# A change to a kernel

A Trainium2 kernel in raw Bass. Each change is traced through the code before it is run; then its result is given, and at the end why.

## The inputs

From the reference program:

~~~python
kernel_name = 'mk_adj_preln_d2_adj_512_bb5bd6'
~~~

The reference program's inputs, by name, type and shape:

~~~text
x: float32 [64, 256, 512]
adj: float32 [64, 256, 256]
L0_gnn_Wq_w: float32 [512, 512]
L0_gnn_Wq_b: float32 [512]
L0_gnn_Wk_w: float32 [512, 512]
L0_gnn_Wk_b: float32 [512]
L0_gnn_Wv_w: float32 [512, 512]
L0_gnn_Wv_b: float32 [512]
L1_gnn_W: float32 [512, 512]
L1_gnn_b: float32 [512]
~~~

## The kernel

This version passes the check below. Parts that the changes do not touch are left out, as marked.

~~~python
import concourse.bass as bass
from concourse import mybir
from contextlib import ExitStack
B, N, D = 64, 256, 512
P = 128
NT = N // P
DC = D // P
HD = D // 2
EPS = 1e-5
def gnn_program(nc, x, adj, wq, bq, wk, bk, wv, bv, w, b, out):
    fp32, f32r = mybir.dt.float32, mybir.dt.float32r
    ALU, ACT, AX = mybir.AluOpType, mybir.ActivationFunctionType, mybir.AxisListType
    ctx = ExitStack()
    with ctx:
        def sb(name, shape, dt=fp32):
            return ctx.enter_context(nc.sbuf_tensor(name, shape, dt))
        def sem(name):
            return ctx.enter_context(nc.semaphore(name))
# ... lines 19 to 21 left out
        with nc.sbuf_tensor("wt", [P, 7, 2, HD + 2], fp32) as wt:
            pass
        wt_lo, wt_hi = sb("wt_lo", [P, 7, 2, HD + 2], f32r), sb("wt_hi", [P, 7, 2, HD + 2], f32r)
        c_cols = sb("c_cols", [P, 4, 2, 2])
# ... lines 26 to 30 left out
        ones = sb("ones", [P, P])
        minus_half = sb("minus_half", [P, NT])
        bq_col, bk_col = sb("bq_col", [P, DC]), sb("bk_col", [P, DC])
        c_part, u_part, bb_part, bb_out = sb("c_part", [P, D]), sb("u_part", [P, D]), sb("bb_part", [P, 1]), sb("bb_out", [P, DC])
        x_in = sb("x_in", [P, NT, D])
        adj_in = sb("adj_in", [P, NT, N])
# ... lines 37 to 42 left out
        h_blocks, ht = sb("h_blocks", [P, DC, N]), sb("ht", [P, DC, N])
        ht_hi, ht_lo = sb("ht_hi", [P, DC, N], f32r), sb("ht_lo", [P, DC, N], f32r)
        with nc.sbuf_tensor("ht_sum", [P, 4, 2, P], fp32) as ht_sum:
# ... lines 46 to 52 left out
        with nc.sbuf_tensor("v", [P, NT, 2, HD + 2], fp32) as v:
# ... lines 54 to 67 left out
        adj_kept, unused_a = sb("adj_kept", [P, NT, N]), sb("unused_a", [P, NT, N])
        x_sum, neg_mean, x_square = sb("x_sum", [P, NT]), sb("neg_mean", [P, NT]), sb("x_square", [P, NT])
        st_1, mv_1 = sb("st_1", [P, NT, 6]), sb("mv_1", [P, NT, 2])
        ve_x, ve_1 = sb("ve_x", [P, NT]), sb("ve_1", [P, NT])
        rs_x, rs_1 = sb("rs_x", [P, NT]), sb("rs_1", [P, NT])
# ... lines 73 to 75 left out
        rsum, rsum1 = sb("rsum", [P, NT]), sb("rsum1", [P, NT])
        dn, d = dn_wide[:, 0:NT], sb("d", [P, NT])
        rinv = sb("rinv", [P, NT])
        s_sum, sd = sb("s_sum", [P, NT]), sb("sd", [P, NT])
        ps = ctx.enter_context(nc.psum_tensor("ps", [P, 8, 512], fp32))
        G, Z, HT, O1 = 0, 2, 2, 4
        O = (6, 2)
        VA, VB, VC, VD = 4, 5, 6, 7
        W_BANKS = (0, 1, 4, 5)
        WV_BANKS = (6, 7, 2, 3)
        U_BANK = 6
        WARM_BANK = 7
        B11, T3, B21, B22, T1, T2, T4 = range(7)
        S1, S2, S3, S4 = range(4)
        V1, V2, V3, V4, V5, V6, V7 = range(7)
# ... lines 91 to 94 left out
        m_done, wvt_done, wvt_kept = sem("m_done"), sem("wvt_done"), sems("wvt_kept")
        m_hi_ready, m_lo_ready = sem("m_hi_ready"), sem("m_lo_ready")
        t_ready, wt_hi_ready, wt_lo_ready = sem("t_ready"), sem("wt_hi_ready"), sem("wt_lo_ready")
        c_cols_ready, c_cols_done = sem("c_cols_ready"), sem("c_cols_done")
# ... lines 99 to 101 left out
        x_loaded, adj_loaded, stored = sem("x_loaded"), sem("adj_loaded"), sem("stored")
        xb_loaded, h_stored, h_blocks_loaded = sem("xb_loaded"), sem("h_stored"), sem("h_blocks_loaded")
        ht_ready = sems("ht_ready")
        x_sum_ready, neg_mean_ready, x_square_ready = sem("x_sum_ready"), sem("neg_mean_ready"), sem("x_square_ready")
        ve_x_done, rs_x_done, ln_x_ready = sem("ve_x_done"), sem("rs_x_done"), sem("ln_x_ready")
# ... lines 107 to 109 left out
        h_ready = sems("h_ready")
        rsum_ready, rsum1_ready, dn_ready, d_ready = (
            sem("rsum_ready"), sem("rsum1_ready"), sem("dn_ready"), sem("d_ready"))
        blocks_loaded, adjt_ready = sem("blocks_loaded"), sem("adjt_ready")
        dn_turned_ready, dn_stored, dn_row_loaded = sem("dn_turned_ready"), sem("dn_stored"), sem("dn_row_loaded")
        ht_done, ht_hi_ready, ht_lo_ready = sems("ht_done"), sems("ht_hi_ready"), sems("ht_lo_ready")
        vk_ready = sems("vk_ready")
        g_done, g_hi_ready, g_lo_ready = sems("g_done"), sems("g_hi_ready"), sems("g_lo_ready")
        v_done, v_hi_ready, v_lo_ready = sems("v_done", 7), sems("v_hi_ready", 3), sems("v_lo_ready", 3)
# ... lines 119 to 130 left out
        s_sum_ready, sd_ready, x1b_ready = sem("s_sum_ready"), sem("sd_ready"), sems("x1b_ready")
        o1_done, y_ready = sems("o1_done"), sems("y_ready")
        block = ctx.enter_context(nc.Block())
        def load_blocks(sp, graph):
            rows = graph.rearrange("(i r t q j) -> q r t i j", i=N // 32, r=32, t=NT, q=P // 32, j=32)
# ... lines 136 to 145 left out
        def steps(eng, step):
            step(0, prev=False, main=False, ahead=True)
            step(1, prev=False, main=True, ahead=True)
            step(2, prev=True, main=True, ahead=True, older=False)
            with eng.Fori(3, B - 1) as this:
                step(this, prev=True, main=True, ahead=True)
            step(B - 1, prev=True, main=True, ahead=True, second=False)
            step(B, prev=True, main=True, ahead=False, second=False)
            step(B + 1, prev=True, main=False, ahead=False, second=False)
        @block.sync
        def _(sp):
            for o in range(DC):
                sp.dma_start(wk_in[:, o, :], wk[o * P:(o + 1) * P, :]).then_inc(wqk_loaded[o], 16)
            sp.dma_start(x_in[:], x[0].rearrange("(t p) d -> p t d", p=P)).then_inc(x_loaded, 16)
            sp.dma_start(wv_in[:], wv.rearrange("(c p) d -> p c d", p=P)).then_inc(wv_loaded, 16)
            sp.dma_start(adj_in[:], adj[0].rearrange("(t p) n -> p t n", p=P)).then_inc(adj_loaded, 16)
            sp.dma_start(xb[:], x[0].rearrange("(t p) d -> p t d", p=P)).then_inc(xb_loaded, 16)
# ... lines 163 to 168 stand in the diff
                    sp.wait_ge(rsum_ready, this)
                    sp.dma_start(adj_in[:], adj_next.rearrange("(t p n) -> p t n", p=P, n=N)).then_inc(adj_loaded, 16)
                if prev and ahead:
                    sp.wait_ge(h_ready[0], this + 1)
                    sp.wait_ge(h_ready[1], this + 1)
                    if older:
                        sp.wait_ge(h_blocks_loaded, (this - 2) * (16 * P // 32))
                    sp.dma_start(h_dram.rearrange("(t p) d -> p t d", p=P), h[:]).then_inc(h_stored, 16)
                if prev and ahead:
                    sp.wait_ge(h_stored, (this - 1) * 16)
# ... lines 179 to 195 stand in the diff
                        sp.wait_ge(dn_row_loaded, (this - 1) * 16)
                    for t in range(NT):
# ... lines 198 to 201 left out
                    sp.dma_start(dn_row[:], dn_dram.rearrange("t q c -> (t q c)").partition_broadcast(P)).then_inc(
                        dn_row_loaded, 16)
# ... lines 204 to 209 stand in the diff
                        sp.dma_start(out[this - 2, t * P:(t + 1) * P, :], y[:, t, :]).then_inc(stored, 16)
            steps(sp, step)
            sp.wait_ge(stored, B * 16 * NT)
        @block.gpsimd
        def _(pool):
            pool.memset(dn_wide[:], 0.0)
            pool.memset(ident[:], 0.0)
            pool.memset(minus_half[:], -0.5).then_inc(ident_zero, 1)
            pool.wait_ge(ident_zero, 1)
            pool.affine_select(out=ident[:], in_=ident[:], compare_op=ALU.not_equal, fill=1.0,
# ... lines 220 to 225 stand in the diff
                pool.wait_ge(ht_ready[1], this)
                pool.tensor_tensor(ht_sum[:, S1], a21, a22, ALU.add).then_inc(ht_sum_ready, 1)
                pool.tensor_tensor(ht_sum[:, S3], a11, a21, ALU.subtract).then_inc(ht_sum_ready, 1)
                pool.wait_ge(ht_sum_ready, 4 * this - 3)
                pool.tensor_tensor(ht_sum[:, S2], ht_sum[:, S1], a11, ALU.subtract).then_inc(ht_sum_ready, 1)
                pool.wait_ge(ht_sum_ready, 4 * this - 1)
                pool.tensor_tensor(ht_sum[:, S4], a12, ht_sum[:, S2], ALU.subtract).then_inc(ht_sum_ready, 1)
            def ht_sums_low(this):
                pool.wait_ge(ht_sum_ready, 4 * this)
                for k in range(2):
                    pair = slice(2 * k, 2 * k + 2)
                    pool.wait_ge(ht_sum_hi_ready, 2 * this - 1 + k)
                    pool.tensor_tensor(ht_sum_lo[:, pair], ht_sum[:, pair], ht_sum_hi[:, pair].bitcast(fp32),
                                       ALU.subtract).then_inc(ht_sum_lo_ready, 1)
            def step(this, prev, main, ahead, older=True, second=True):
                if prev:
                    pool.wait_ge(adjt_ready, this - 1)
                    pool.wait_ge(p_ready[1], this - 1)
                    if main:
                        pool.wait_ge(ht_lo_ready[1], this)
                    for t in range(NT):
# ... lines 247 to 258 stand in the diff
                    if prev:
                        pool.wait_ge(d_ready, this - 1)
                        pool.wait_ge(dn_turned_ready, this - 1)
                    pool.wait_ge(rsum_ready, this)
                    pool.tensor_tensor(rsum1[:], rsum[:], ones[:, 0:NT], ALU.add).then_inc(rsum1_ready, 1)
# ... lines 264 to 279 stand in the diff
                    pool.wait_ge(xb_loaded, this * 16)
# ... lines 281 to 289 stand in the diff
            act.dma_start(bq_col[:], bq.rearrange("(c p) -> p c", p=P),
                          allow_slow_non_contiguous=True).then_inc(columns_loaded, 16)
# ... lines 292 to 297 left out
            def m_high():
                for c in range(DC):
                    act.wait_ge(m_done, c + 1)
                    act.activation(m_hi[:, c, :], ps[:, W_BANKS[c], :], ACT.Copy).then_inc(m_hi_ready, 1)
            def wvt_keep():
                for c in range(2, DC):
                    act.wait_ge(wvt_done, c + 1)
# ... lines 305 to 310 stand in the diff
                    elif block in (B21, B22):
                        act.wait_ge(wvt_kept[1], 2)
# ... lines 313 to 321 stand in the diff
            def keep_p1(this):
                act.wait_ge(v_done[V1], this)
                act.activation(v_p1[:], ps[:, VA, 0:HD + 2], ACT.Copy).then_inc(v_p1_ready, 1)
            def keep_p5(this):
                act.wait_ge(v_done[V5], this)
                act.activation(v_p5[:], ps[:, VC, 0:HD], ACT.Copy).then_inc(v_p5_ready, 1)
            def ht_sums_high(this):
                for k in range(2):
                    pair = slice(2 * k, 2 * k + 2)
                    act.wait_ge(ht_sum_ready, 4 * this - 1 + k)
                    act.activation(ht_sum_hi[:, pair], ht_sum[:, pair], ACT.Copy).then_inc(ht_sum_hi_ready, 1)
            def g_high(j, this):
                act.wait_ge(g_done[j], this)
                for m in range(2 * j, 2 * j + 2):
                    last = act.activation(g_hi[:, m, :], ps[:, G + j, m % 2 * N:m % 2 * N + N],
                                          ACT.Identity, bias=u_col[:, m:m + 1])
                last.then_inc(g_hi_ready[j], 1)
            def layer_norm_x(this, prev, older):
                act.wait_ge(ln_x_ready, this + 1)
                if prev and older:
                    act.wait_ge(h_stored, (this - 2) * 16)
                for t in range(NT):
                    act.activation(h[:, t, :], x_in[:, t, :], ACT.Relu, scale=rs_x[:, t:t + 1],
                                   bias=nb_x[:, t:t + 1]).then_inc(h_ready[t], 1)
            def x_sums(graph):
                act.wait_ge(x_loaded, graph * 16)
                for t in range(NT):
                    last = act.activation(unused_x[:, t, :], x_in[:, t, :], ACT.Copy, accum_out=x_sum[:, t:t + 1])
                last.then_inc(x_sum_ready, 1)
            def x_squares(graph):
                act.wait_ge(neg_mean_ready, graph)
                for t in range(NT):
# ... lines 354 to 365 stand in the diff
                    hat_high(this - 1)
                if main:
# ... lines 368 to 376 left out
                                       bias=nb_1[:, t:t + 1]).then_inc(h1_ready[t], 1)
                if main:
# ... lines 379 to 396 stand in the diff
                                       ht[:, 2 * j:2 * j + 2, :].rearrange("p c n -> p (c n)"),
                                       ACT.Copy).then_inc(ht_hi_ready[j], 1)
                    m_high()
# ... lines 400 to 407 stand in the diff
                        act.activation(z_hi[:, 2 * j:2 * j + 2, :].rearrange("p c n -> p (c n)"),
                                       ps[:, Z + j, :], ACT.Copy).then_inc(z_hi_ready[j], 1)
                if main:
                    act.wait_ge(v21_ready, this)
# ... lines 412 to 423 stand in the diff
                if main and ahead:
                    for j in range(2):
                        if not prev:
                            act.wait_ge(ht_done[j], this + 1)
                            act.wait_ge(ht_sum_ready, 4 * this)
                            act.activation(ht[:, 2 * j:2 * j + 2, :].rearrange("p c n -> p (c n)"),
                                           ps[:, HT + j, :], ACT.Copy).then_inc(ht_ready[j], 1)
                        act.wait_ge(ht_ready[j], this + 1)
# ... lines 432 to 449 stand in the diff
            dve.memset(ones[:], 1.0).then_inc(consts_ready, 1)
            dve.wait_ge(consts_ready, 1)
            dve.tensor_copy(v_hi[:, :, 0, HD:HD + 2], ones[:, 0:2 * NT].rearrange("p (t a) -> p t a", t=NT))
            dve.tensor_scalar(v_lo[:, :, 0, HD:HD + 2], ones[:, 0:2 * NT].rearrange("p (t a) -> p t a", t=NT),
                              0.0, None, ALU.mult).then_inc(consts_ready, 1)
            dve.memset(c_cols[:], 0.0).then_inc(consts_ready, 1)
            dve.wait_ge(columns_loaded, 32)
            dve.tensor_tensor_reduce(out=bb_out[:], in0=bq_col[:], in1=bk_col[:], scale=1.0, scalar=0.0,
                                     op0=ALU.mult, op1=ALU.add, accum_out=bb_part[:]).then_inc(bb_part_ready, 1)
            for o in range(DC):
                dve.wait_ge(wqk_loaded[o], 32)
                if o == 0:
                    dve.tensor_scalar(c_part[:], wk_in[:, o, :], bq_col[:, o:o + 1], None, ALU.mult)
                    dve.tensor_scalar(u_part[:], wq_in[:, o, :], bk_col[:, o:o + 1], None,
                                      ALU.mult).then_inc(parts_ready, 1)
                else:
                    dve.wait_ge(parts_ready, o)
                    dve.scalar_tensor_tensor(c_part[:], wk_in[:, o, :], bq_col[:, o:o + 1], c_part[:],
                                             ALU.mult, ALU.add)
                    dve.scalar_tensor_tensor(u_part[:], wq_in[:, o, :], bk_col[:, o:o + 1], u_part[:],
                                             ALU.mult, ALU.add).then_inc(parts_ready, 1)
            def m_low():
                for c in range(DC):
                    dve.wait_ge(m_hi_ready, c + 1)
                    dve.tensor_tensor(m_lo[:, c, :], ps[:, W_BANKS[c], :], m_hi[:, c, :].bitcast(fp32),
                                      ALU.subtract).then_inc(m_lo_ready, 1)
            def bias_products():
                dve.wait_ge(u_done, 1)
                dve.tensor_copy(u_col[:], ps[:, U_BANK, 0:DC])
                dve.tensor_copy(bb_col[:], ps[:, U_BANK, DC:DC + 1]).then_inc(u_ready, 1)
                c0, c1 = ps[:, U_BANK, DC + 1:DC + 3], ps[:, U_BANK, DC + 3:DC + 5]
                dve.wait_ge(consts_ready, 3)
                dve.tensor_copy(c_cols[:, 0, :, 0], c0).then_inc(c_cols_done, 1)
                dve.tensor_copy(c_cols[:, 1, :, 0], c1)
                dve.tensor_copy(c_cols[:, 2, :, 0], c0)
                dve.wait_ge(c_cols_done, 1)
                dve.tensor_tensor(c_cols[:, 3, :, 0], c1, c_cols[:, 0, :, 0], ALU.subtract).then_inc(c_cols_ready, 1)
# ... lines 487 to 492 stand in the diff
                dve.tensor_tensor(half(T3), half(B22), half(T3), ALU.subtract).then_inc(t_ready, 1)
# ... lines 494 to 509 stand in the diff
            def g_low(j, this):
                dve.wait_ge(g_hi_ready[j], this)
                for m in range(2 * j, 2 * j + 2):
                    last = dve.scalar_tensor_tensor(
                        g_lo[:, m, :], ps[:, G + j, m % 2 * N:m % 2 * N + N], u_col[:, m:m + 1],
                        g_hi[:, m, :].bitcast(fp32), ALU.add, ALU.subtract)
                last.then_inc(g_lo_ready[j], 1)
            def value_u2(this):
                dve.wait_ge(v_done[V6], this)
                dve.wait_ge(v_p1_ready, this)
                dve.tensor_tensor(v_u2[:], ps[:, VB, 0:HD + 2], v_p1[:], ALU.add).then_inc(v_u2_ready, 1)
            def value_u3(this):
                dve.wait_ge(v_done[V7], this)
                dve.tensor_tensor(v_u3[:], ps[:, VB, 0:HD + 2], v_p1[:], ALU.add).then_inc(v_u3_ready, 1)
            def value_sums(this):
                dve.wait_ge(v_done[V4], this)
# ... lines 526 to 529 left out
                dve.wait_ge(v_done[V3], this)
# ... lines 531 to 534 left out
            def value_low(this):
                dve.wait_ge(v_hi_ready[0], this)
                dve.tensor_tensor(v_lo[:, 0, 0, 0:HD], ps[:, VA, 0:HD], v_hi[:, 0, 0, 0:HD].bitcast(fp32),
                                  ALU.subtract).then_inc(v_lo_ready[0], 1)
# ... lines 539 to 541 left out
                dve.tensor_tensor(v_lo[:, 0, 1, 0:HD], v[:, 0, 1, 0:HD], v_hi[:, 0, 1, 0:HD].bitcast(fp32),
                                  ALU.subtract).then_inc(v_lo_ready[1], 1)
            def value_low_lower(this):
                dve.wait_ge(v_hi_ready[2], this)
                dve.tensor_tensor(v_lo[:, 1, :, 0:HD], v[:, 1, :, 0:HD], v_hi[:, 1, :, 0:HD].bitcast(fp32),
                                  ALU.subtract).then_inc(v_lo_ready[2], 1)
            def x_mean(graph):
                dve.wait_ge(x_sum_ready, graph)
                dve.tensor_scalar(neg_mean[:], x_sum[:], -1.0 / D, None, ALU.mult).then_inc(neg_mean_ready, 1)
            def x_variance(graph):
                dve.wait_ge(x_square_ready, graph)
                dve.tensor_scalar(ve_x[:], x_square[:], 1.0 / D, EPS, ALU.mult, ALU.add).then_inc(ve_x_done, 1)
            def x_shift(graph):
                dve.wait_ge(rs_x_done, graph)
                dve.wait_ge(neg_mean_ready, graph)
                dve.tensor_tensor(nb_x[:], neg_mean[:], rs_x[:], ALU.mult).then_inc(ln_x_ready, 1)
            def transpose_h(this):
                dve.wait_ge(h_blocks_loaded, (this - 1) * (16 * P // 32))
                dve.wait_ge(ht_sum_ready, 4 * this)
                for j in range(2):
                    dve.wait_ge(ht_hi_ready[j], this)
                    dve.wait_ge(ht_lo_ready[j], this)
                    dve.transpose(ht[:, 2 * j:2 * j + 2, :].rearrange("p c n -> p (c n)"),
                                  h_blocks[:, 2 * j:2 * j + 2, :].rearrange("p c n -> p (c n)")).then_inc(ht_ready[j], 1)
# ... lines 566 to 572 left out
            def turn_dn(this, prev):
                dve.wait_ge(dn_ready, this)
# ... lines 575 to 577 left out
            def add_bias(t, this):
                dve.scalar_tensor_tensor(x1b[:, t, :], b_row[:], sd[:, t:t + 1], x1[:, t, :],
                                         ALU.mult, ALU.add).then_inc(x1b_ready[t], 1)
            def p_low(this):
                for t in range(NT):
                    dve.wait_ge(p_hi_ready[t], this)
                    dve.tensor_tensor(p_lo[:, t, :], p[:, t, :], p_hi[:, t, :].bitcast(fp32),
                                      ALU.subtract).then_inc(p_lo_ready[t], 1)
            def step(this, prev, main, ahead, older=True, second=True):
                if prev:
                    dve.wait_ge(xb_ready, this - 1)
                    for t in range(NT):
                        dve.wait_ge(o_done[t], this - 1)
                        dve.reciprocal(rinv[:, t:t + 1], ps[:, O[t], HD:HD + 1]).then_inc(rinv_ready[t], 1)
                        dve.wait_ge(rinv_ready[t], this - 1)
                        dve.scalar_tensor_tensor(halves(x1[:, t, :]), ps[:, O[t]:O[t] + 2, 0:HD], rinv[:, t:t + 1],
                                                 halves(xb[:, t, :]), ALU.mult, ALU.add).then_inc(x1_ready[t], 1)
                        dve.wait_ge(x1_ready[t], this - 1)
                        last = dve.bn_stats(st_1[:, t, :], x1[:, t, :])
                    last.then_inc(bn_1_done, 1)
                    if older:
                        dve.wait_ge(y_ready[1], this - 2)
                    dve.wait_ge(dn_ready, this - 1)
                    dve.wait_ge(bn_1_done, this - 1)
                    dve.tensor_scalar(d[:], dn[:], 1.0, None, ALU.mult).then_inc(d_ready, 1)
                    for t in range(NT):
                        last = dve.bn_aggr(mv_1[:, t, :], st_1[:, t, :])
                    last.then_inc(mv_1_done, 1)
                    dve.wait_ge(mv_1_done, this - 1)
                    dve.tensor_scalar(ve_1[:], mv_1[:, :, 1], EPS, None, ALU.add).then_inc(ve_1_done, 1)
                    if main:
                        transpose_adjacency(this, prev)
                    dve.wait_ge(d_ready, this - 1)
                    dve.wait_ge(rs_1_done, this - 1)
                    dve.tensor_tensor(sc_1[:], rs_1[:], d[:], ALU.mult).then_inc(sc_1_done, 1)
                    dve.wait_ge(sc_1_done, this - 1)
                    dve.scalar_tensor_tensor(nb_1[:], mv_1[:, :, 0], -1.0, sc_1[:], ALU.mult,
                                             ALU.mult).then_inc(ln_1_ready, 1)
# ... lines 616 to 619 left out
                    for t in range(NT):
                        dve.wait_ge(h1_ready[t], this - 1)
                        dve.tensor_tensor(h1_lo[:, t, :], h1[:, t, :], h1_hi[:, t, :].bitcast(fp32),
                                          ALU.subtract).then_inc(h1_lo_ready[t], 1)
# ... lines 624 to 635 left out
                if prev and ahead:
                    transpose_h(this)
                if ahead and not main:
                    x_mean(this + 1)
                    x_variance(this + 1)
                    x_shift(this + 1)
                    for j in range(2):
                        dve.wait_ge(ht_done[j], this + 1)
                        dve.tensor_copy(ht[:, 2 * j:2 * j + 2, :].rearrange("p c n -> p (c n)"),
                                        ps[:, HT + j, :]).then_inc(ht_ready[j], 1)
# ... lines 646 to 662 stand in the diff
                        dve.tensor_tensor(z_lo[:, 2 * j:2 * j + 2, :].rearrange("p c n -> p (c n)"),
                                          ps[:, Z + j, :],
                                          z_hi[:, 2 * j:2 * j + 2, :].rearrange("p c n -> p (c n)").bitcast(fp32),
# ... lines 666 to 675 stand in the diff
                    p_low(this)
                if main:
# ... lines 678 to 680 left out
                    for t in range(NT):
                        last = dve.tensor_tensor_reduce(
                            out=unused_a[:, t, :], in0=adj_kept[:, t, :], in1=dn_row[:], scale=1.0,
                            scalar=dn[:, t:t + 1], op0=ALU.mult, op1=ALU.add, accum_out=s_sum[:, t:t + 1])
                    last.then_inc(s_sum_ready, 1)
# ... lines 686 to 709 stand in the diff
                    for t in range(NT):
                        dve.wait_ge(o1_done[t], this - 1)
                        dve.wait_ge(x1b_ready[t], this - 1)
                        dve.scalar_tensor_tensor(y[:, t, :], ps[:, O1 + t, :], d[:, t:t + 1], x1b[:, t, :],
                                                 ALU.mult, ALU.add).then_inc(y_ready[t], 1)
            steps(dve, step)
        @block.tensor
        def _(pe):
# ... lines 718 to 726 left out
            def warm_up():
                pe.wait_ge(consts_ready, 1)
                for k in range(12):
                    pe.matmul(ps[:, WARM_BANK, 0:P], ones[:], ones[:], start=True, stop=True)
            def m_product(parts):
                for o in parts:
                    pe.wait_ge(wqk_loaded[o], 32)
                    for c in range(DC):
                        last = pe.matmul(ps[:, W_BANKS[c], :], wk_in[:, o, c * P:(c + 1) * P], wq_in[:, o, :],
                                         start=(o == 0), stop=(o == DC - 1))
                        if o == DC - 1:
                            last.then_inc(m_done, 1)
            def transpose_wv(parts):
                for c in parts:
                    for o in range(DC):
                        last = pe.transpose(ps[:, WV_BANKS[c], o * P:(o + 1) * P], wv_in[:, o, c * P:(c + 1) * P],
                                            ident[:])
                    last.then_inc(wvt_done, 1)
            def transpose_ht(this):
                pe.wait_ge(h_ready[0], this)
                pe.wait_ge(h_ready[1], this)
                for c in range(DC):
                    for t in range(NT):
                        last = pe.transpose(ps[:, HT + c // 2, c % 2 * N + t * P:c % 2 * N + (t + 1) * P],
                                            h[:, t, c * P:(c + 1) * P], ident[:])
                    if c % 2:
                        last.then_inc(ht_done[c // 2], 1)
            def bias_products():
                pe.wait_ge(parts_ready, DC)
                pe.wait_ge(bb_part_ready, 1)
                for m in range(DC):
                    pe.matmul(ps[:, U_BANK, m:m + 1], u_part[:, m * P:(m + 1) * P], ones[:, 0:1],
                              start=True, stop=True)
                pe.matmul(ps[:, U_BANK, DC:DC + 1], ones[:], bb_part[:], start=True, stop=True)
                for m in range(DC):
                    last = pe.matmul(ps[:, U_BANK, DC + 1 + m:DC + 2 + m], c_part[:, m * P:(m + 1) * P], ones[:, 0:1],
                                     start=True, stop=True)
                last.then_inc(u_done, 1)
            def value(k, bank, left, cols, block, width, first=True):
                product(ps[:, bank, 0:width], 2, left, cols,
                        (wt_hi[:, block, :, 0:width], wt_lo[:, block, :, 0:width]), first).then_inc(v_done[k], 1)
            def values(this, prev, older):
# ... lines 769 to 772 left out
                def weights_ready(k):
                    if not prev:
                        pe.wait_ge(wt_lo_ready, k)
                upper, lower, whole = slice(0, P), slice(P, 2 * P), slice(0, P)
# ... lines 777 to 795 stand in the diff
                    pe.wait_ge(ht_lo_ready[0], this)
                    pe.wait_ge(ht_lo_ready[1], this)
                    for m in range(DC):
                        cols = slice(m * P, (m + 1) * P)
                        last = product(ps[:, G + m // 2, m % 2 * N:m % 2 * N + N], DC,
                                       (m_hi, m_lo), cols, (ht_hi, ht_lo))
                        if m % 2:
                            last.then_inc(g_done[m // 2], 1)
                    values(this, prev, older)
                if prev:
                    pe.wait_ge(hat_lo_ready, this - 1)
                    pe.wait_ge(h1_lo_ready[1], this - 1)
                    for m in range(DC):
                        cols = slice(m * P, (m + 1) * P)
                        last = product(ps[:, Z + m // 2, m % 2 * N:m % 2 * N + N], NT,
                                       (h1_hi, h1_lo), cols, (hat_hi, hat_lo))
                        if m % 2:
                            last.then_inc(z_done[m // 2], 1)
                if main:
                    pe.wait_ge(g_lo_ready[1], this)
                    for t in range(NT):
                        cols = slice(t * P, (t + 1) * P)
                        product(ps[:, G + t, 0:N], DC,
                                (g_hi, g_lo), cols, (ht_hi, ht_lo)).then_inc(s_done[t], 1)
                if ahead and not main:
                    warm_up()
                    m_product(range(DC - 1))
                    pe.wait_ge(ident_ready, 1)
                    transpose_ht(this + 1)
# ... lines 825 to 832 stand in the diff
                    pe.wait_ge(m_lo_ready, DC)
                if main and ahead and not prev:
# ... lines 835 to 845 left out
                if main:
# ... lines 847 to 851 left out
                    pe.wait_ge(v12_ready, this)
                    pe.wait_ge(v21_ready, this)
# ... lines 854 to 861 stand in the diff
                                           (v_hi[:, :, a, 0:width], v_lo[:, :, a, 0:width]))
                        last.then_inc(o_done[t], 1)
# ... lines 864 to 866 left out
def kernel(**inputs):
# ... lines 868 to 877 left out
    out = nc.dram_tensor("out_dram", (B, N, D), _mybir.dt.float32, kind="ExternalOutput").ap()
# ... lines 879 to 881 left out
~~~

## The check

Each version is built for the chip and then run in the instruction-level simulator with its race detector on. The run must end, and the outputs must be finite and agree with the reference within bounds. A version can fail by a data race, a semaphore race, a deadlock, NaN or inf, wrong values, a read of memory that it has not written, or a refusal by the build. The simulator fills memory that was never written with NaN and refuses most reads of bytes that still belong to an earlier tile. The race detector takes semaphore waits and drains, with what follows from them, as order. Queue order serves between TensorE's matmuls and transposes, except in the row-tile case below; on another engine it does not order a compute instruction's write after an earlier compute instruction's read, whatever the distance. It also counts as data races, when nothing orders them, two engines on one PSUM bank and 32-partition quadrant, reads included; two matmuls from different row tiles of one tiling mode into one bank and quadrant; and two Pool instructions in which different Q7 cores both read or both write the same 16 partitions, the cores being counted from each operand's start partition. A wait on an engine's compute instruction covers its earlier compute instructions. Most reads of SBUF or PSUM bytes last written under another tensor's name are refused, padding included.

## Change 1, to the kernel above

~~~diff
--- before.py
+++ after.py
@@ -163,6 +163,9 @@
             load_blocks(sp, adj.rearrange("g n m -> (g n m)")[0:N * N])
             sp.dma_start(w_in[:], w.rearrange("(c p) d -> p c d", p=P)).then_inc(w_loaded, 16)
             adj_flat, x_flat = adj.rearrange("g n m -> (g n m)"), x.rearrange("g n d -> (g n d)")
+            def load_x(this):
+                x_second = x_flat[bass.ds(sp.snap((this + 1) * (N * D)), N * D)]
+                sp.dma_start(x_in[:], x_second.rearrange("(t p d) -> p t d", p=P, d=D)).then_inc(x_loaded, 16)
             def step(this, prev, main, ahead, older=True, second=True):
                 if main and ahead:
                     adj_next = adj_flat[bass.ds(sp.snap(this * (N * N)), N * N)]
@@ -179,17 +182,13 @@
                     if older:
                         sp.wait_ge(ht_ready[1], this)
                     load_h_blocks(sp)
-                if second:
-                    x_second = x_flat[bass.ds(sp.snap((this + 1) * (N * D)), N * D)]
-                    if not prev:
-                        sp.wait_ge(h_ready[0], this + 1)
-                        sp.wait_ge(h_ready[1], this + 1)
-                    sp.dma_start(x_in[:], x_second.rearrange("(t p d) -> p t d", p=P, d=D)).then_inc(x_loaded, 16)
                 if main and prev:
                     x_this = x_flat[bass.ds(sp.snap((this - 1) * (N * D)), N * D)]
                     sp.wait_ge(x1_ready[0], this - 1)
                     sp.wait_ge(x1_ready[1], this - 1)
                     sp.dma_start(xb[:], x_this.rearrange("(t p d) -> p t d", p=P, d=D)).then_inc(xb_loaded, 16)
+                if second and prev:
+                    load_x(this)
                 if main:
                     sp.wait_ge(dn_turned_ready, this)
                     if prev:
@@ -204,6 +203,10 @@
                 if main and ahead:
                     sp.wait_ge(adjt_ready, this)
                     load_blocks(sp, adj_next)
+                if second and not prev:
+                    sp.wait_ge(h_ready[0], this + 1)
+                    sp.wait_ge(h_ready[1], this + 1)
+                    load_x(this)
                 if prev:
                     for t in range(NT):
                         sp.wait_ge(y_ready[t], this - 1)
@@ -220,6 +223,9 @@
                                base=0, pattern=[[-1, P]], channel_multiplier=1).then_inc(ident_ready, 1)
             pool.wait_ge(consts_ready, 1)
             pool.wait_ge(ident_ready, 1)
+            def x_power(graph):
+                pool.wait_ge(ve_x_done, graph)
+                pool.tensor_tensor(rs_x[:], ve_x[:], minus_half[:], ALU.pow).then_inc(rs_x_done, 1)
             def ht_sums(this):
                 a11, a12, a21, a22 = (ht[:, 2 * i:2 * i + 2, t * P:(t + 1) * P] for t in range(NT) for i in range(2))
                 pool.wait_ge(ht_ready[0], this)
@@ -247,12 +253,12 @@
                         diagonal = adjt[:, t, t * P:(t + 1) * P]
                         last = pool.tensor_tensor(diagonal, diagonal, ident[:], ALU.add)
                     last.then_inc(hat_ready, 1)
+                    if main:
+                        ht_sums_low(this)
                     pool.wait_ge(hat_hi_ready, this - 1)
                     if older:
                         pool.wait_ge(z_done[1], this - 2)
                     pool.tensor_tensor(hat_lo[:], adjt[:], hat_hi[:].bitcast(fp32), ALU.subtract).then_inc(hat_lo_ready, 1)
-                    if main:
-                        ht_sums_low(this)
                     pool.wait_ge(ve_1_done, this - 1)
                     pool.tensor_tensor(rs_1[:], ve_1[:], minus_half[:], ALU.pow).then_inc(rs_1_done, 1)
                 if main:
@@ -264,16 +270,9 @@
                     pool.wait_ge(rsum1_ready, this)
                     pool.tensor_tensor(dn[:], rsum1[:], minus_half[:], ALU.pow).then_inc(dn_ready, 1)
                 if ahead and not main:
-                    pool.wait_ge(ve_x_done, this + 1)
-                    pool.tensor_tensor(rs_x[:], ve_x[:], minus_half[:], ALU.pow).then_inc(rs_x_done, 1)
+                    x_power(this + 1)
                     ht_sums(this + 1)
                     ht_sums_low(this + 1)
-                if main and ahead and prev:
-                    pool.wait_ge(v_done[V3], this)
-                    ht_sums(this + 1)
-                if second:
-                    pool.wait_ge(ve_x_done, this + 2)
-                    pool.tensor_tensor(rs_x[:], ve_x[:], minus_half[:], ALU.pow).then_inc(rs_x_done, 1)
                 if main:
                     if not prev:
                         pool.wait_ge(bias_rows_loaded, 32)
@@ -281,9 +280,13 @@
                     for t in range(NT):
                         last = pool.tensor_tensor(xb[:, t, :], xb[:, t, :], bv_row[:], ALU.add)
                     last.then_inc(xb_ready, 1)
-                if main and ahead and not prev:
+                if main and not prev:
+                    x_power(this + 1)
+                if main and ahead:
                     pool.wait_ge(v_done[V3], this)
                     ht_sums(this + 1)
+                if second and main:
+                    x_power(this + 2)
             steps(pool, step)
         @block.scalar
         def _(act):
@@ -305,6 +308,9 @@
                     act.activation(wt[:, B21:B21 + 2, c - 2, 0:HD], halves(ps[:, WV_BANKS[c], :]),
                                    ACT.Copy).then_inc(wvt_kept[1], 1)
             def wt_high():
+                act.wait_ge(c_cols_ready, 1)
+                act.activation(wt_hi[:, B11:B21 + 1:2, :, HD:HD + 2], c_cols[:, 0:2], ACT.Copy)
+                act.activation(wt_hi[:, T2:T4 + 1, :, HD:HD + 2], c_cols[:, 2:4], ACT.Copy).then_inc(wt_hi_ready, 1)
                 for block in (B11, T2, T1, T4, B21, T3, B22):
                     if block == B11:
                         act.wait_ge(wvt_kept[0], 2)
@@ -313,9 +319,6 @@
                     else:
                         act.wait_ge(t_ready, {T1: 1, T2: 2, T3: 3, T4: 4}[block])
                     act.activation(wt_hi[:, block, :, 0:HD], wt[:, block, :, 0:HD], ACT.Copy).then_inc(wt_hi_ready, 1)
-                act.wait_ge(c_cols_ready, 1)
-                act.activation(wt_hi[:, B11:B21 + 1:2, :, HD:HD + 2], c_cols[:, 0:2], ACT.Copy)
-                act.activation(wt_hi[:, T2:T4 + 1, :, HD:HD + 2], c_cols[:, 2:4], ACT.Copy).then_inc(wt_hi_ready, 1)
             def w_high():
                 act.wait_ge(w_loaded, 16)
                 act.activation(w_hi[:], w_in[:], ACT.Copy).then_inc(w_hi_ready, 1)
@@ -354,12 +357,23 @@
                     last = act.activation(unused_x[:, t, :], x_in[:, t, :], ACT.Square, bias=neg_mean[:, t:t + 1],
                                           accum_out=x_square[:, t:t + 1])
                 last.then_inc(x_square_ready, 1)
+            def keep_adjacency(graph, main=False):
+                act.wait_ge(adj_loaded, graph * 16)
+                if main:
+                    act.wait_ge(sd_ready, graph - 1)
+                for t in range(NT):
+                    last = act.activation(adj_kept[:, t, :], adj_in[:, t, :], ACT.Copy,
+                                          accum_out=rsum[:, t:t + 1])
+                last.then_inc(rsum_ready, 1)
             def hat_high(this):
                 act.wait_ge(hat_ready, this)
                 act.activation(hat_hi[:], adjt[:], ACT.Copy).then_inc(hat_hi_ready, 1)
             def step(this, prev, main, ahead, older=True, second=True):
-                if main and ahead:
+                if main and ahead and prev:
                     layer_norm_x(this, prev, older)
+                if main and prev:
+                    ht_sums_high(this)
+                    keep_adjacency(this, True)
                 if prev:
                     if older:
                         act.wait_ge(z_done[1], this - 2)
@@ -379,18 +393,19 @@
                     keep_p1(this)
                     g_high(1, this)
                     keep_p5(this)
-                    if second:
-                        x_sums(this + 2)
+                    if not prev:
+                        x_sums(this + 1)
                     act.wait_ge(v_done[V2], this)
                     act.activation(v_hi[:, 0, 0, 0:HD], ps[:, VA, 0:HD], ACT.Copy).then_inc(v_hi_ready[0], 1)
-                    if second:
-                        x_squares(this + 2)
+                    if not prev:
+                        x_squares(this + 1)
                     act.wait_ge(v12_ready, this)
                     act.activation(v_hi[:, 0, 1, 0:HD], v[:, 0, 1, 0:HD], ACT.Copy).then_inc(v_hi_ready[1], 1)
                 if ahead and not main:
                     x_sums(this + 1)
                     x_squares(this + 1)
                     layer_norm_x(this, prev, older)
+                    keep_adjacency(this + 1)
                     for j in range(2):
                         act.wait_ge(ht_ready[j], this + 1)
                         act.activation(ht_hi[:, 2 * j:2 * j + 2, :].rearrange("p c n -> p (c n)"),
@@ -400,8 +415,7 @@
                     wvt_keep()
                     ht_sums_high(this + 1)
                     wt_high()
-                    x_sums(this + 2)
-                    x_squares(this + 2)
+                    w_high()
                 if prev:
                     for j in range(2):
                         act.wait_ge(z_done[j], this - 1)
@@ -412,12 +426,16 @@
                     act.wait_ge(v22_ready, this)
                     act.activation(v_hi[:, 1, :, 0:HD], v[:, 1, :, 0:HD], ACT.Copy).then_inc(v_hi_ready[2], 1)
                     for t in range(NT):
-                        if ahead and prev and t:
-                            ht_sums_high(this + 1)
+                        if t and not prev:
+                            layer_norm_x(this, prev, older)
+                        if t and second and prev:
+                            x_sums(this + 2)
                         act.wait_ge(s_done[t], this)
                         act.wait_ge(vk_ready[t], this)
                         act.activation(e[:, t, :], ps[:, G + t, 0:N], ACT.Exp,
                                        bias=vk[:, t:t + 1]).then_inc(e_ready[t], 1)
+                    if second and prev:
+                        x_squares(this + 2)
                     for t in range(NT):
                         act.wait_ge(p_ready[t], this)
                         act.activation(p_hi[:, t, :], p[:, t, :], ACT.Copy).then_inc(p_hi_ready[t], 1)
@@ -432,18 +450,9 @@
                         act.activation(ht_hi[:, 2 * j:2 * j + 2, :].rearrange("p c n -> p (c n)"),
                                        ht[:, 2 * j:2 * j + 2, :].rearrange("p c n -> p (c n)"),
                                        ACT.Copy).then_inc(ht_hi_ready[j], 1)
-                    if not prev:
-                        ht_sums_high(this + 1)
-                if ahead:
-                    act.wait_ge(adj_loaded, (this + 1) * 16)
-                    if main:
-                        act.wait_ge(sd_ready, this)
-                    for t in range(NT):
-                        last = act.activation(adj_kept[:, t, :], adj_in[:, t, :], ACT.Copy,
-                                              accum_out=rsum[:, t:t + 1])
-                    last.then_inc(rsum_ready, 1)
                 if main and not prev:
-                    w_high()
+                    x_sums(this + 2)
+                    x_squares(this + 2)
             steps(act, step)
         @block.vector
         def _(dve):
@@ -487,6 +496,9 @@
             def wt_sums():
                 def half(block):
                     return wt[:, block, :, 0:HD]
+                dve.wait_ge(wvt_kept[0], 2)
+                dve.tensor_tensor(half(T1), half(T3), half(B11), ALU.subtract).then_inc(t_ready, 1)
+                bias_products()
                 dve.wait_ge(wvt_kept[1], 2)
                 dve.wait_ge(t_ready, 1)
                 dve.tensor_tensor(half(T2), half(B22), half(T1), ALU.subtract).then_inc(t_ready, 1)
@@ -494,16 +506,16 @@
                 dve.wait_ge(t_ready, 2)
                 dve.tensor_tensor(half(T4), half(B21), half(T2), ALU.subtract).then_inc(t_ready, 1)
             def wt_low():
-                dve.wait_ge(t_ready, 4)
-                for k, block in enumerate((B11, T2, T1, T4, B21, T3, B22)):
-                    dve.wait_ge(wt_hi_ready, k + 1)
-                    dve.tensor_tensor(wt_lo[:, block, :, 0:HD], wt[:, block, :, 0:HD],
-                                      wt_hi[:, block, :, 0:HD].bitcast(fp32), ALU.subtract).then_inc(wt_lo_ready, 1)
-                dve.wait_ge(wt_hi_ready, 8)
+                dve.wait_ge(wt_hi_ready, 1)
                 dve.tensor_tensor(wt_lo[:, B11:B21 + 1:2, :, HD:HD + 2], c_cols[:, 0:2],
                                   wt_hi[:, B11:B21 + 1:2, :, HD:HD + 2].bitcast(fp32), ALU.subtract)
                 dve.tensor_tensor(wt_lo[:, T2:T4 + 1, :, HD:HD + 2], c_cols[:, 2:4],
                                   wt_hi[:, T2:T4 + 1, :, HD:HD + 2].bitcast(fp32), ALU.subtract).then_inc(wt_lo_ready, 1)
+                dve.wait_ge(t_ready, 4)
+                for k, block in enumerate((B11, T2, T1, T4, B21, T3, B22)):
+                    dve.wait_ge(wt_hi_ready, k + 2)
+                    dve.tensor_tensor(wt_lo[:, block, :, 0:HD], wt[:, block, :, 0:HD],
+                                      wt_hi[:, block, :, 0:HD].bitcast(fp32), ALU.subtract).then_inc(wt_lo_ready, 1)
             def w_low():
                 dve.wait_ge(w_hi_ready, 1)
                 dve.tensor_tensor(w_lo[:], w_in[:], w_hi[:].bitcast(fp32), ALU.subtract).then_inc(w_lo_ready, 1)
@@ -646,17 +658,14 @@
                     for c in range(2):
                         dve.wait_ge(wvt_done, c + 1)
                         dve.tensor_copy(wt[:, B11:B11 + 2, c, 0:HD], halves(ps[:, WV_BANKS[c], :])).then_inc(wvt_kept[0], 1)
-                    dve.wait_ge(wvt_kept[0], 2)
-                    dve.tensor_tensor(wt[:, T1, :, 0:HD], wt[:, T3, :, 0:HD], wt[:, B11, :, 0:HD],
-                                      ALU.subtract).then_inc(t_ready, 1)
-                if main:
+                if main:
+                    if not prev:
+                        x_mean(this + 1)
                     value_u3(this)
-                    if second:
-                        x_mean(this + 2)
                     value_sums(this)
                     value_low(this)
-                    if second:
-                        x_variance(this + 2)
+                    if not prev:
+                        x_variance(this + 1)
                 if prev:
                     for j in range(2):
                         dve.wait_ge(z_hi_ready[j], this - 1)
@@ -666,10 +675,12 @@
                                           ALU.subtract).then_inc(z_lo_ready[j], 1)
                 if main:
                     value_low_lower(this)
-                    if second:
-                        x_shift(this + 2)
+                    if not prev:
+                        x_shift(this + 1)
                     dve.wait_ge(adjt_ready, this)
                     for t in range(NT):
+                        if t and second and prev:
+                            x_mean(this + 2)
                         dve.wait_ge(e_ready[t], this)
                         dve.tensor_tensor(p[:, t, :], e[:, t, :], adjt[:, t, :], ALU.mult).then_inc(p_ready[t], 1)
                 if main and not prev:
@@ -686,24 +697,28 @@
                     dve.wait_ge(s_sum_ready, this)
                     dve.tensor_tensor(sd[:], s_sum[:], dn[:], ALU.mult).then_inc(sd_ready, 1)
                 if main and prev:
+                    if second:
+                        x_variance(this + 2)
                     p_low(this)
+                    if second:
+                        x_shift(this + 2)
                 if ahead:
                     for j in range(2):
                         dve.wait_ge(ht_hi_ready[j], this + 1)
                         dve.tensor_tensor(ht_lo[:, 2 * j:2 * j + 2, :].rearrange("p c n -> p (c n)"),
-                                          ht[:, 2 * j:2 * j + 2, :].rearrange("p c n -> p (c n)"),
+                                          ht[:, 2 * j:2 * j + 2, :].rearrange("p c n -> p (c n)") if prev
+                                          else ps[:, HT + j, :],
                                           ht_hi[:, 2 * j:2 * j + 2, :].rearrange("p c n -> p (c n)").bitcast(fp32),
                                           ALU.subtract).then_inc(ht_lo_ready[j], 1)
                     if not main:
                         m_low()
-                        bias_products()
                         wt_sums()
                         wt_low()
+                    elif not prev:
+                        w_low()
                         x_mean(this + 2)
                         x_variance(this + 2)
                         x_shift(this + 2)
-                    elif not prev:
-                        w_low()
                 if prev:
                     if older:
                         dve.wait_ge(stored, (this - 2) * (16 * NT))
@@ -777,19 +792,25 @@
                 if prev and older:
                     pe.wait_ge(y_ready[0], this - 2)
                     pe.wait_ge(y_ready[1], this - 2)
-                weights_ready(8)
+                weights_ready(2)
                 value(V1, VA, ht_rows(0), upper, B11, HD + 2)
                 pe.wait_ge(ht_sum_lo_ready, 2 * this)
+                weights_ready(3)
                 value(V6, VB, sums(S2), whole, T2, HD + 2)
                 if prev:
                     pe.wait_ge(x1_ready[0], this - 1)
+                weights_ready(4)
                 value(V5, VC, sums(S1), whole, T1, HD)
+                weights_ready(5)
                 value(V4, VD, ht_rows(1), lower, T4, HD + 2)
                 pe.wait_ge(v_p1_ready, this)
+                weights_ready(6)
                 value(V2, VA, ht_rows(1), upper, B21, HD + 2, first=False)
                 pe.wait_ge(v_u2_ready, this)
+                weights_ready(7)
                 value(V7, VB, sums(S3), whole, T3, HD, first=False)
                 pe.wait_ge(v_p5_ready, this)
+                weights_ready(8)
                 value(V3, VC, sums(S4), whole, B22, HD, first=False)
             def step(this, prev, main, ahead, older=True, second=True):
                 if main:
@@ -825,8 +846,8 @@
                     pe.wait_ge(wv_loaded, 16)
                     transpose_wv(range(2))
                     m_product(range(DC - 1, DC))
-                    pe.wait_ge(ht_ready[0], this + 1)
-                    pe.wait_ge(ht_ready[1], this + 1)
+                    pe.wait_ge(ht_lo_ready[0], this + 1)
+                    pe.wait_ge(ht_lo_ready[1], this + 1)
                     transpose_wv(range(2, DC))
                     pe.wait_ge(wvt_kept[0], 2)
                     bias_products()
@@ -854,8 +875,8 @@
                     pe.wait_ge(vk_ready[1], this)
                     for t in range(NT):
                         if ahead and not prev and t:
-                            pe.wait_ge(ht_ready[0], this + 1)
-                            pe.wait_ge(ht_ready[1], this + 1)
+                            pe.wait_ge(ht_lo_ready[0], this + 1)
+                            pe.wait_ge(ht_lo_ready[1], this + 1)
                         cols = slice(t * P, (t + 1) * P)
                         for a, width in enumerate((HD + 2, HD)):
                             last = product(ps[:, O[t] + a, 0:width], NT, (p_hi, p_lo), cols,
~~~

### Trace

1. The hunks in order.
 - SP: `load_x` moves x_in's load after xb's load (prev), or to the end after `h_ready` (not prev). Touches x_in, x_loaded.
 - Pool: `x_power` replaces inline pow (rs_x, rs_x_done). `ht_sums_low` goes before hat_lo. The tail becomes x_power(this+1) (step 1), ht_sums(this+1), x_power(this+2).
 - ACT: in `wt_high` the c_cols columns come first. `keep_adjacency` moves to step 0 and to the start of main-and-prev steps. `ht_sums_high` moves to the next step's start. layer_norm_x, x_sums, x_squares and w_high move.
 - DVE: T1 and bias_products go into `wt_sums`; wt_low is renumbered. x_mean, x_variance and x_shift move. Early ht_lo reads `ps[:, HT + j, :]`, banks 2 and 3.
 - PE: graded weights_ready; ht_lo_ready replaces ht_ready in two places.

2. Do the x counts line up? x_loaded is 16 from the prologue. Step 0 waits h_ready 1 and loads x[1] (32); step 1 waits h_ready 2 and loads x[2] (48); step 2 loads x[3] (64). ACT runs x_sums(1) in step 0, x_sums(2) and x_sums(3) in step 1, and x_sums(4) in step 2. Step 62 loads and sums graph 64; step 63 has second=False and normalises graph 64. Every graph is taken exactly once.

3. Has `load_x` in prev steps lost its read guard? It prints no wait, but `second and prev` implies prev and ahead, where SP has already run `sp.wait_ge(h_ready[0], this + 1)` and the same for h_ready[1]. Those increments come from the last readers of x_in, and x_squares of that graph is earlier on ACT. That chain also passed the former x_loaded value, so two loads never share the count in flight. Closed.

4. Step 1 by hand for a cycle.
 - ACT: keep_p5, x_sums(2) (x_loaded 32, already issued in step 0), v_hi, x_squares(2) on neg_mean_ready 2.
 - DVE runs x_mean(2) before value_u3, needing only x_sums(2), which needs V5, not V7 or V3. x_variance(2) follows value_low; value_low needs v_hi_ready[1], after x_squares(2). No circle.
 - Pool x_power(2) needs only ve_x_done 2. DVE x_shift(2) precedes the p loop.
 - ACT then does e[0], layer_norm_x(1) on ln_x_ready 2, and e[1]. PE has both scores issued before its printed later section, so e[1] is not held by h.
 - The end: SP loads x[2] after h_ready 2; ACT x_sums(3); DVE x_mean(3) after w_low; Pool x_power(3) after V3 and ht_ready 2. All are produced earlier.

5. Step 2 and a middle step.
 - ACT starts layer_norm_x (ln_x_ready this+1 from the previous step), `ht_sums_high(this)` (ht_sum_ready up to 4·this, made by Pool in the previous step), then keep_adjacency(this) on sd_ready this-1, made by DVE in the previous step.
 - Pool's ht_sums_low needs only those high parts; hat_high follows on ACT. hat_ready is raised by Pool before ht_sums_low, so the swap adds no cycle.
 - x_sums(this+2) lies between e[0] and e[1]; SP's load before it needs h_ready, ht_ready[1] at this, and x1_ready at this-1, none depending on e. x_mean(this+2) sits between the p products, matching. x_squares precedes p_hi; x_variance follows sd; x_shift needs x_power(this+2), which waits V3 and ht_ready this+1, the latter from the earlier transpose_h. It ends without a circle.

6. Adjacency counts. rsum_ready becomes 1 in step 0, nothing in step 1, 2 in step 2, and 64 in step 64. SP waits rsum_ready this in steps 1..63, then loads graph this+1; step 63 gives adj_loaded 64·16, which keep_adjacency(64) awaits. Overwriting adj_kept follows sd_ready this-1, after DVE's reductions. Overwriting rsum is safe too: sd depends on dn_ready, raised by Pool after rsum1.

7. Reuse of small statistics. Is neg_mean overwritten by x_mean while x_shift of the preceding graph still reads it on the same engine? x_mean waits x_sum_ready, raised after ACT's layer_norm_x, which waited ln_x_ready from that x_shift. The same chain orders x_sum, ve_x, rs_x, nb_x and unused_x. In step 1 between graphs 1 and 2, layer_norm_x(0) supplies it; between 2 and 3, layer_norm_x(1). Closed.

8. ht_sum buffers. Pool's ht_sums(this+1) is held by v_done[V3] at this. V3 follows PE's wait ht_sum_lo_ready 2·this, so low and high parts were read. ht_sum_hi's overwrite waits 4·this-1, past V3. Closed.

9. PSUM banks 2 and 3. The Trainium skill's PSUM page makes two engines in one bank and quadrant a collision, reads included. In step 1 ACT copies bank 2+j, writes ht_hi, then raises ht_hi_ready[j]; DVE reads bank 2+j only then. While DVE reads bank 2, ACT may read bank 3, a different bank. In step 0 DVE does both reads. PE's writers are transpose_wv(2..3) and O[1]=2, banks 2 and 3; both now follow ht_lo_ready, this+1, on both halves, later than ACT's reads. O[0] uses 6 and 7. Does step 1's ht_lo wait on the O[1] product? It waits on ht_hi_ready[j], which ACT raises after the ht_done[j] of `transpose_ht`, issued by PE before that product, so no. VectorE may read fp32 PSUM with one PSUM input; legal.

10. Weight setup in step 0.
 - DVE: ht_lo, m_low, T1 (wvt_kept[0] is 2), bias_products on u_done, T2 to T4.
 - PE: after ht_lo_ready, transposes wv 2..3, waits wvt_kept[0], does its bias products. It needs nothing from wt_high.
 - ACT: wvt_keep, ht_sums_high(1), then c_cols_ready 1; reachable. c_cols_ready is DVE's last such write, covering its earlier columns.
 - wt_hi_ready: columns 1, then B11 2, T2 3, T1 4, T4 5, B21 6, T3 7, B22 8; wt_low waits k+2. wt_lo_ready takes the same numbers, and PE's V1, V6, V5, V4, V2, V7, V3 use exactly B11, T2, T1, T4, B21, T3, B22 at 2..8.
 - Bank 6 (U_BANK, VC) is first rewritten by V5 after wt_lo_ready 4, which follows DVE's bank 6 reads. Closed.

11. Left-out lines (PE's early transposes, vk, turn_dn) decide nothing printed here to fail. Overlap of step 1's layer_norm_x with h's earlier reads closes through ht_ready.

12. Weighing: no failing access was found. The riskiest new one is DVE's ht_lo read of banks 2 and 3, closed by `pe.wait_ge(ht_lo_ready[1], this + 1)` and by act's ht_hi_ready order. The forecast is that the version passes.

Verdict before the run: it passes the check (chance of passing: 85 in 100).

### Result

The version passed the check. It also gave the right result on a Trainium2 chip.

## Why change 1 passed

A near version deadlocked:

~~~text
DeadlockException: Deadlock detected!
simulate(): machine quiescent with 54 timeline(s) still parked — deadlock:
  core 0 I-1350: parked on SemWait { wait: SyncWait { sync_type: semaphore, id: 215, ant_name: Some("hat_lo_ready"), wait_mode: sem_ge_imm, wait_value: Some(63), wait_reg: None }, receive_overhead_ns: 11 }
  core 0 I-231: parked on SemWait { wait: SyncWait { sync_type: semaphore, id: 156, ant_name: Some("dn_turned_ready"), wait_mode: sem_ge_imm, wait_value: Some(64), wait_reg: None }, receive_overhead_ns: 0 }
[cut]
~~~

From that version to this one:

~~~diff
--- before.py
+++ after.py
@@ -256,8 +256,4 @@
                     if main:
                         ht_sums_low(this)
-                    if older:
-                        pool.wait_ge(y_ready[1], this - 2)
-                    pool.wait_ge(dn_ready, this - 1)
-                    pool.tensor_tensor(d[:], dn[:], ones[:, 0:NT], ALU.mult).then_inc(d_ready, 1)
                     pool.wait_ge(hat_hi_ready, this - 1)
                     if older:
@@ -376,6 +372,6 @@
                 if main and ahead and prev:
                     layer_norm_x(this, prev, older)
+                if main and prev:
                     ht_sums_high(this)
-                if ahead and prev:
                     keep_adjacency(this, True)
                 if prev:
@@ -612,5 +608,9 @@
                         last = dve.bn_stats(st_1[:, t, :], x1[:, t, :])
                     last.then_inc(bn_1_done, 1)
+                    if older:
+                        dve.wait_ge(y_ready[1], this - 2)
+                    dve.wait_ge(dn_ready, this - 1)
                     dve.wait_ge(bn_1_done, this - 1)
+                    dve.tensor_scalar(d[:], dn[:], 1.0, None, ALU.mult).then_inc(d_ready, 1)
                     for t in range(NT):
                         last = dve.bn_aggr(mv_1[:, t, :], st_1[:, t, :])
~~~

The change moves ACT's `ht_sums_high` and the adjacency copy from late in one step to the start of the next. The step that makes the data used to be guarded by `ahead`; the step that now does the work must follow `main`. They differ in step 64, `step(B, prev=True, main=True, ahead=False, second=False)`, which computes graph 64 without preparing another.

The line that keeps it right is `if main and prev:` above `ht_sums_high(this)` and `keep_adjacency(this, True)`. ACT makes ht_sum_hi_ready 2 in step 0, then 2 in each of steps 2 to 64: 128. rsum_ready ends at 64.

The near version put the first under `main and ahead and prev` and the second under `ahead and prev`, so step 64 skipped both. ht_sum_hi_ready stopped at 126, while Pool's `ht_sums_low(64)` waits for 127 before the hat_lo write. That fits the parked wait on hat_lo_ready 63, a count that Pool reaches only after `ht_sums_low(64)`. PE's printed wait for it at 64 comes after `pe.wait_ge(ht_sum_lo_ready, 2 * this)`, which wants 128 and cannot pass either, so the printed code does not show which engine holds this entry. rsum_ready stopped at 63, so dn_ready 64 could not come, which fits SP's wait on dn_turned_ready 64. The Pool and ACT entries are cut, so that chain is read from the counts in the printed code, which force it.

The rule comes from the code: a wait ends only when its count is reached. Moving the d product is not needed to explain the hang, since Pool meets `ht_sums_low` first.

The trace in hindsight. Step 6 decided most: it counted rsum_ready to 64 in step 64 and adj_loaded to 64·16. That closes the SP half of the near version's hang. Step 5 followed step 2 and a middle step but did not count `ht_sums_high` in step 64, the other half; step 1 recorded "main-and-prev steps" for `keep_adjacency` alone, and for `ht_sums_high` only "the next step's start".

Steps 4 and 6 lean on left-out lines, for value_low's wait on v_hi_ready[1] and for the dn_ready wait before sd. Step 9's list of PE writers leaves out Z and `transpose_ht`, which also use banks 2 and 3; DVE's new read occurs only in steps 0 and 1, before the first Z product. The pass settles those doubts for the checker.

To carry over. When work is moved from the end of one pipeline step to the start of the next, recheck its guard in the drain steps and count the semaphore through the last graph, here step 64, where main holds and ahead does not.
